# Field-column transposes split over two PSUM banks and two copy engines, with diagonals, picks, gram blocks and top-layer steps rescheduled to match

A Trainium2 kernel in raw Bass, reviewed for correctness before it was run.

## The reference

~~~python
import numpy as np
import jax
import jax.numpy as jnp
def _softmax(x, axis=-1):
    return jax.nn.softmax(x, axis=axis)
def _gelu(x):
    return jax.nn.gelu(x, approximate=True)
def _silu(x):
    return jax.nn.silu(x)
def _sigmoid(x):
    return jax.nn.sigmoid(x)
def _layernorm(x, axis=-1, eps=1e-05):
    m = jnp.mean(x, axis=axis, keepdims=True)
    v = jnp.var(x, axis=axis, keepdims=True)
    return (x - m) / jnp.sqrt(v + eps)
def _scatter_add(tgt, idx, src, axis=0):
    return tgt.at[idx].add(src)
def _segment_sum(src, seg, n):
    return jax.ops.segment_sum(src, seg, n)
kernel_name = 'mk_dlrm_tower_d1_rec_r8_4de1dd'
def setup_inputs(seed: int=0):
    np.random.seed(seed)
    _w = jnp.asarray
    def _rec_inputs():
        import jax
        import jax.numpy as jnp
        _tk = jax.random.key(seed)
        dense_ctx = jax.random.normal(jax.random.fold_in(_tk, 190), (1024, 16), jnp.float32)
        ids = jnp.stack([jax.random.randint(jax.random.fold_in(_tk, 200 + f), (1024,), 0, v, jnp.int32) for f, v in enumerate([1000, 125000, 12500, 12500, 125000, 1250, 1000, 12500, 12500, 125000, 125000, 12500, 1000, 1250, 1000, 125000, 125000, 1250, 12500, 12500, 1250, 1250, 1250, 12500, 1250, 125000, 125000, 125000, 12500, 1250, 12500, 125000, 1000, 1000, 1250, 12500, 125000, 125000, 1000])], axis=1)
        tbl_0 = 0.05 * jax.random.normal(jax.random.fold_in(_tk, 500 + 0), (1000, 16), jnp.float32)
        tbl_1 = 0.05 * jax.random.normal(jax.random.fold_in(_tk, 500 + 1), (125000, 16), jnp.float32)
        tbl_2 = 0.05 * jax.random.normal(jax.random.fold_in(_tk, 500 + 2), (12500, 16), jnp.float32)
        tbl_3 = 0.05 * jax.random.normal(jax.random.fold_in(_tk, 500 + 3), (12500, 16), jnp.float32)
        tbl_4 = 0.05 * jax.random.normal(jax.random.fold_in(_tk, 500 + 4), (125000, 16), jnp.float32)
        tbl_5 = 0.05 * jax.random.normal(jax.random.fold_in(_tk, 500 + 5), (1250, 16), jnp.float32)
        tbl_6 = 0.05 * jax.random.normal(jax.random.fold_in(_tk, 500 + 6), (1000, 16), jnp.float32)
        tbl_7 = 0.05 * jax.random.normal(jax.random.fold_in(_tk, 500 + 7), (12500, 16), jnp.float32)
        tbl_8 = 0.05 * jax.random.normal(jax.random.fold_in(_tk, 500 + 8), (12500, 16), jnp.float32)
        tbl_9 = 0.05 * jax.random.normal(jax.random.fold_in(_tk, 500 + 9), (125000, 16), jnp.float32)
        tbl_10 = 0.05 * jax.random.normal(jax.random.fold_in(_tk, 500 + 10), (125000, 16), jnp.float32)
        tbl_11 = 0.05 * jax.random.normal(jax.random.fold_in(_tk, 500 + 11), (12500, 16), jnp.float32)
        tbl_12 = 0.05 * jax.random.normal(jax.random.fold_in(_tk, 500 + 12), (1000, 16), jnp.float32)
        tbl_13 = 0.05 * jax.random.normal(jax.random.fold_in(_tk, 500 + 13), (1250, 16), jnp.float32)
        tbl_14 = 0.05 * jax.random.normal(jax.random.fold_in(_tk, 500 + 14), (1000, 16), jnp.float32)
        tbl_15 = 0.05 * jax.random.normal(jax.random.fold_in(_tk, 500 + 15), (125000, 16), jnp.float32)
        tbl_16 = 0.05 * jax.random.normal(jax.random.fold_in(_tk, 500 + 16), (125000, 16), jnp.float32)
        tbl_17 = 0.05 * jax.random.normal(jax.random.fold_in(_tk, 500 + 17), (1250, 16), jnp.float32)
        tbl_18 = 0.05 * jax.random.normal(jax.random.fold_in(_tk, 500 + 18), (12500, 16), jnp.float32)
        tbl_19 = 0.05 * jax.random.normal(jax.random.fold_in(_tk, 500 + 19), (12500, 16), jnp.float32)
        tbl_20 = 0.05 * jax.random.normal(jax.random.fold_in(_tk, 500 + 20), (1250, 16), jnp.float32)
        tbl_21 = 0.05 * jax.random.normal(jax.random.fold_in(_tk, 500 + 21), (1250, 16), jnp.float32)
        tbl_22 = 0.05 * jax.random.normal(jax.random.fold_in(_tk, 500 + 22), (1250, 16), jnp.float32)
        tbl_23 = 0.05 * jax.random.normal(jax.random.fold_in(_tk, 500 + 23), (12500, 16), jnp.float32)
        tbl_24 = 0.05 * jax.random.normal(jax.random.fold_in(_tk, 500 + 24), (1250, 16), jnp.float32)
        tbl_25 = 0.05 * jax.random.normal(jax.random.fold_in(_tk, 500 + 25), (125000, 16), jnp.float32)
        tbl_26 = 0.05 * jax.random.normal(jax.random.fold_in(_tk, 500 + 26), (125000, 16), jnp.float32)
        tbl_27 = 0.05 * jax.random.normal(jax.random.fold_in(_tk, 500 + 27), (125000, 16), jnp.float32)
        tbl_28 = 0.05 * jax.random.normal(jax.random.fold_in(_tk, 500 + 28), (12500, 16), jnp.float32)
        tbl_29 = 0.05 * jax.random.normal(jax.random.fold_in(_tk, 500 + 29), (1250, 16), jnp.float32)
        tbl_30 = 0.05 * jax.random.normal(jax.random.fold_in(_tk, 500 + 30), (12500, 16), jnp.float32)
        tbl_31 = 0.05 * jax.random.normal(jax.random.fold_in(_tk, 500 + 31), (125000, 16), jnp.float32)
        tbl_32 = 0.05 * jax.random.normal(jax.random.fold_in(_tk, 500 + 32), (1000, 16), jnp.float32)
        tbl_33 = 0.05 * jax.random.normal(jax.random.fold_in(_tk, 500 + 33), (1000, 16), jnp.float32)
        tbl_34 = 0.05 * jax.random.normal(jax.random.fold_in(_tk, 500 + 34), (1250, 16), jnp.float32)
        tbl_35 = 0.05 * jax.random.normal(jax.random.fold_in(_tk, 500 + 35), (12500, 16), jnp.float32)
        tbl_36 = 0.05 * jax.random.normal(jax.random.fold_in(_tk, 500 + 36), (125000, 16), jnp.float32)
        tbl_37 = 0.05 * jax.random.normal(jax.random.fold_in(_tk, 500 + 37), (125000, 16), jnp.float32)
        tbl_38 = 0.05 * jax.random.normal(jax.random.fold_in(_tk, 500 + 38), (1000, 16), jnp.float32)
        _rk = jax.random.fold_in(_tk, 7)
        W_top1 = 0.0606339 * jax.random.normal(jax.random.fold_in(_tk, 801), (272, 512), jnp.float32)
        W_top2 = 0.0441942 * jax.random.normal(jax.random.fold_in(_tk, 802), (512, 256), jnp.float32)
        W_top3 = 0.0625 * jax.random.normal(jax.random.fold_in(_tk, 803), (256, 1), jnp.float32)
        b_top1 = jnp.zeros((512,), jnp.float32)
        b_top2 = jnp.zeros((256,), jnp.float32)
        return (dense_ctx, ids, tbl_0, tbl_1, tbl_2, tbl_3, tbl_4, tbl_5, tbl_6, tbl_7, tbl_8, tbl_9, tbl_10, tbl_11, tbl_12, tbl_13, tbl_14, tbl_15, tbl_16, tbl_17, tbl_18, tbl_19, tbl_20, tbl_21, tbl_22, tbl_23, tbl_24, tbl_25, tbl_26, tbl_27, tbl_28, tbl_29, tbl_30, tbl_31, tbl_32, tbl_33, tbl_34, tbl_35, tbl_36, tbl_37, tbl_38, W_top1, b_top1, W_top2, b_top2, W_top3)
    dense_ctx, ids, tbl_0, tbl_1, tbl_2, tbl_3, tbl_4, tbl_5, tbl_6, tbl_7, tbl_8, tbl_9, tbl_10, tbl_11, tbl_12, tbl_13, tbl_14, tbl_15, tbl_16, tbl_17, tbl_18, tbl_19, tbl_20, tbl_21, tbl_22, tbl_23, tbl_24, tbl_25, tbl_26, tbl_27, tbl_28, tbl_29, tbl_30, tbl_31, tbl_32, tbl_33, tbl_34, tbl_35, tbl_36, tbl_37, tbl_38, W_top1, b_top1, W_top2, b_top2, W_top3 = _rec_inputs()
    def _L0_rec_setup():
        import jax, jax.numpy as jnp
        import numpy as np
        NUM_FIELD = 39
        CIN_SIZE = [128, 128]
        EMBED_DIM = 16
        BATCH = 256
        key = jax.random.key(seed)
        k1, k2, k3 = jax.random.split(key, 3)
        x_emb = jax.random.normal(k1, (BATCH, NUM_FIELD, EMBED_DIM), dtype=jnp.float32)
        W0 = jax.random.normal(k2, (CIN_SIZE[0], NUM_FIELD * NUM_FIELD), dtype=jnp.float32) * 0.02
        W1 = jax.random.normal(k3, (CIN_SIZE[1], CIN_SIZE[0] * NUM_FIELD), dtype=jnp.float32) * 0.02
        return {'x_emb': x_emb, 'W0': W0, 'W1': W1}
    _L0_rec_all = _L0_rec_setup()
    _L0_rec_in = {k: v for k, v in _L0_rec_all.items() if k in ('W0', 'W1')}
    del _L0_rec_all
    return {'dense_ctx': dense_ctx, 'ids': ids, 'tbl_0': tbl_0, 'tbl_1': tbl_1, 'tbl_2': tbl_2, 'tbl_3': tbl_3, 'tbl_4': tbl_4, 'tbl_5': tbl_5, 'tbl_6': tbl_6, 'tbl_7': tbl_7, 'tbl_8': tbl_8, 'tbl_9': tbl_9, 'tbl_10': tbl_10, 'tbl_11': tbl_11, 'tbl_12': tbl_12, 'tbl_13': tbl_13, 'tbl_14': tbl_14, 'tbl_15': tbl_15, 'tbl_16': tbl_16, 'tbl_17': tbl_17, 'tbl_18': tbl_18, 'tbl_19': tbl_19, 'tbl_20': tbl_20, 'tbl_21': tbl_21, 'tbl_22': tbl_22, 'tbl_23': tbl_23, 'tbl_24': tbl_24, 'tbl_25': tbl_25, 'tbl_26': tbl_26, 'tbl_27': tbl_27, 'tbl_28': tbl_28, 'tbl_29': tbl_29, 'tbl_30': tbl_30, 'tbl_31': tbl_31, 'tbl_32': tbl_32, 'tbl_33': tbl_33, 'tbl_34': tbl_34, 'tbl_35': tbl_35, 'tbl_36': tbl_36, 'tbl_37': tbl_37, 'tbl_38': tbl_38, 'W_top1': W_top1, 'b_top1': b_top1, 'W_top2': W_top2, 'b_top2': b_top2, 'W_top3': W_top3, 'L0_rec_W0': _L0_rec_in['W0'], 'L0_rec_W1': _L0_rec_in['W1']}
def reference(dense_ctx, ids, tbl_0, tbl_1, tbl_2, tbl_3, tbl_4, tbl_5, tbl_6, tbl_7, tbl_8, tbl_9, tbl_10, tbl_11, tbl_12, tbl_13, tbl_14, tbl_15, tbl_16, tbl_17, tbl_18, tbl_19, tbl_20, tbl_21, tbl_22, tbl_23, tbl_24, tbl_25, tbl_26, tbl_27, tbl_28, tbl_29, tbl_30, tbl_31, tbl_32, tbl_33, tbl_34, tbl_35, tbl_36, tbl_37, tbl_38, W_top1, b_top1, W_top2, b_top2, W_top3, L0_rec_W0, L0_rec_W1):
    import jax
    import jax.numpy as jnp
    def _L0_rec_ref(x_emb, W0, W1):
        import jax, jax.numpy as jnp
        import numpy as np
        NUM_FIELD = 39
        CIN_SIZE = [128, 128]
        EMBED_DIM = 16
        BATCH = 256
        B, F, D = x_emb.shape
        x = x_emb
        outs = []
        for W in (W0, W1):
            last = x.shape[1]
            inter = (x[:, :, None, :] * x_emb[:, None, :, :]).reshape(B, last * F, D)
            x = jnp.einsum('bid,hi->bhd', inter, W)
            outs.append(x.sum(axis=-1))
        return jnp.concatenate(outs, axis=-1)
    e = jnp.stack([tbl_0[ids[:, 0]], tbl_1[ids[:, 1]], tbl_2[ids[:, 2]], tbl_3[ids[:, 3]], tbl_4[ids[:, 4]], tbl_5[ids[:, 5]], tbl_6[ids[:, 6]], tbl_7[ids[:, 7]], tbl_8[ids[:, 8]], tbl_9[ids[:, 9]], tbl_10[ids[:, 10]], tbl_11[ids[:, 11]], tbl_12[ids[:, 12]], tbl_13[ids[:, 13]], tbl_14[ids[:, 14]], tbl_15[ids[:, 15]], tbl_16[ids[:, 16]], tbl_17[ids[:, 17]], tbl_18[ids[:, 18]], tbl_19[ids[:, 19]], tbl_20[ids[:, 20]], tbl_21[ids[:, 21]], tbl_22[ids[:, 22]], tbl_23[ids[:, 23]], tbl_24[ids[:, 24]], tbl_25[ids[:, 25]], tbl_26[ids[:, 26]], tbl_27[ids[:, 27]], tbl_28[ids[:, 28]], tbl_29[ids[:, 29]], tbl_30[ids[:, 30]], tbl_31[ids[:, 31]], tbl_32[ids[:, 32]], tbl_33[ids[:, 33]], tbl_34[ids[:, 34]], tbl_35[ids[:, 35]], tbl_36[ids[:, 36]], tbl_37[ids[:, 37]], tbl_38[ids[:, 38]]], axis=1)
    z = _L0_rec_ref(e, L0_rec_W0, L0_rec_W1)
    z = z.reshape(z.shape[0], -1)
    h = jnp.concatenate([z, dense_ctx], axis=1)
    h = jnp.maximum(h @ W_top1 + b_top1, 0.0)
    h = jnp.maximum(h @ W_top2 + b_top2, 0.0)
    y = h @ W_top3
    return y
_drawn_inputs = setup_inputs
def setup_inputs(seed=0):
    import zlib
    import numpy as np
    out = dict(_drawn_inputs(seed))
    spreads = {'b_top1': (0.0, 0.1), 'b_top2': (0.0, 0.1)}
    factors = {'tbl_0': 8.0,
     'tbl_1': 8.0,
     'tbl_2': 8.0,
     'tbl_3': 8.0,
     'tbl_4': 8.0,
     'tbl_5': 8.0,
     'tbl_6': 8.0,
     'tbl_7': 8.0,
     'tbl_8': 8.0,
     'tbl_9': 8.0,
     'tbl_10': 8.0,
     'tbl_11': 8.0,
     'tbl_12': 8.0,
     'tbl_13': 8.0,
     'tbl_14': 8.0,
     'tbl_15': 8.0,
     'tbl_16': 8.0,
     'tbl_17': 8.0,
     'tbl_18': 8.0,
     'tbl_19': 8.0,
     'tbl_20': 8.0,
     'tbl_21': 8.0,
     'tbl_22': 8.0,
     'tbl_23': 8.0,
     'tbl_24': 8.0,
     'tbl_25': 8.0,
     'tbl_26': 8.0,
     'tbl_27': 8.0,
     'tbl_28': 8.0,
     'tbl_29': 8.0,
     'tbl_30': 8.0,
     'tbl_31': 8.0,
     'tbl_32': 8.0,
     'tbl_33': 8.0,
     'tbl_34': 8.0,
     'tbl_35': 8.0,
     'tbl_36': 8.0,
     'tbl_37': 8.0,
     'tbl_38': 8.0,
     'L0_rec_W1': 8.0}
    for name, (base, spread) in spreads.items():
        noise = np.random.default_rng([zlib.crc32(name.encode()), seed]).standard_normal(out[name].shape)
        drawn = base * np.exp(spread * noise) if base else spread * noise
        out[name] = jnp.asarray(drawn.astype(out[name].dtype))
    for name, factor in factors.items():
        out[name] = (out[name] * factor).astype(out[name].dtype)
    return out
~~~

## The kernel before

This version passed the check below.

~~~python
from contextlib import ExitStack
import concourse.bass as bass
from concourse import mybir
F32 = mybir.dt.float32
BF16 = mybir.dt.bfloat16
I32 = mybir.dt.int32
ALU = mybir.AluOpType
ACT = mybir.ActivationFunctionType
P = 128
FIELDS = 39
WIDTH = 16
BATCH = 1024
TILES = BATCH // P
CHUNKS = 4
CB = P // CHUNKS
COLS = WIDTH * CB
BLOCKS = 4
BB = CB // BLOCKS
PARTS = 3
R = 3
GROUPS = 7
PAIRS = R * FIELDS
GROUP_ROWS = [PAIRS] * 6 + [2 * FIELDS]
ITEMS = 1 + GROUPS
PF = PARTS * FIELDS
J = FIELDS + 1
H = 128
HID1, HID2 = 512, 256
M1, M2 = HID1 // P, HID2 // P
HALF = WIDTH // 2
C_PICK = 0
C_SPREAD = C_PICK + ITEMS * PAIRS
C_IDENT = C_SPREAD + J
C_MASK = C_IDENT + P
C_ALL = C_MASK + BB
def build(nc, ids, tables, consts, w0a, w0b, w1, dense, wt1, wtd, b1, wt2, b2, wt3, out):
    with ExitStack() as ctx:
        def sb(name, shape, dt=F32):
            return ctx.enter_context(nc.sbuf_tensor(name, shape, dt))
        def pb(name):
            return ctx.enter_context(nc.psum_tensor(name, [P, 512], F32))
        def sem(name):
            return ctx.enter_context(nc.semaphore(name))
        ids_sb = sb("ids_sb", [P, TILES, FIELDS], I32)
        rows_now = sb("rows_now", [P, FIELDS], I32)
        consts_sb = sb("consts_sb", [P, C_ALL])
        consts_bf = sb("consts_bf", [P, C_MASK], BF16)
        emb = sb("emb", [P, FIELDS, WIDTH])
        rest = sb("rest", [P, FIELDS, WIDTH])
        parts = sb("parts", [P, PARTS, FIELDS, WIDTH], BF16)
        cols = sb("cols", [P, P, WIDTH], BF16)
        left = sb("left", [P, COLS])
        pairs = sb("pairs", [P, 2, GROUPS, COLS])
        w0 = sb("w0", [P, GROUPS, H])
        w0_other = sb("w0_other", [P, GROUPS, H])
        w1_sb = sb("w1_sb", [P, FIELDS, H])
        spread_e = sb("spread_e", [P, 2, BLOCKS, J, BB])
        x1_sb = sb("x1_sb", [P, BLOCKS, H])
        gram = sb("gram", [P, J, P])
        z2_sb = sb("z2_sb", [P, P])
        dense_sb = sb("dense_sb", [WIDTH, BATCH])
        wtd_sb = sb("wtd_sb", [WIDTH, HID1])
        dense_part = sb("dense_part", [P, M1, BATCH])
        wt1_sb = sb("wt1_sb", [P, 2, HID1])
        b1_sb = sb("b1_sb", [P, M1])
        wt2_sb = sb("wt2_sb", [P, M1, HID2])
        b2_sb = sb("b2_sb", [P, M2])
        wt3_sb = sb("wt3_sb", [P, M2])
        hid1_sum = sb("hid1_sum", [P, M1, P])
        hid1 = sb("hid1", [P, M1, P])
        hid2 = sb("hid2", [P, M2, P])
        y_sb = sb("y_sb", [1, BATCH])
        pick_ps = [pb("pick_ps0"), pb("pick_ps1")]
        x1_ps = [pb("x1_ps0"), pb("x1_ps1")]
        gram_ps = [pb("gram_ps0"), pb("gram_ps1")]
        spread_ps = pb("spread_ps")
        misc_ps = pb("misc_ps")
        ids_loaded = sem("ids_loaded")
        consts_loaded = sem("consts_loaded")
        dense_loaded = sem("dense_loaded")
        w0_loaded = sem("w0_loaded")
        w1_loaded = sem("w1_loaded")
        mlp_loaded = sem("mlp_loaded")
        constants_ready = sem("constants_ready")
        w0_ready = sem("w0_ready")
        dense_done = sem("dense_done")
        dense_copied = sem("dense_copied")
        rows_ready = sem("rows_ready")
        rows_seen = sem("rows_seen")
        gathered = sem("gathered")
        split_step = sem("split_step")
        split_done = sem("split_done")
        turned = sem("turned")
        cols_copied = sem("cols_copied")
        picked = sem("picked")
        left_copied = sem("left_copied")
        pairs_done = sem("pairs_done")
        spread_done = sem("spread_done")
        diag_done = sem("diag_done")
        x1_done = sem("x1_done")
        x1_copied = sem("x1_copied")
        gram_done = sem("gram_done")
        gram_copied = sem("gram_copied")
        z2_done = sem("z2_done")
        z2_copied = sem("z2_copied")
        hid1_done = sem("hid1_done")
        hid1_added = sem("hid1_added")
        hid1_ready = sem("hid1_ready")
        hid2_done = sem("hid2_done")
        hid2_ready = sem("hid2_ready")
        score_done = sem("score_done")
        score_copied = sem("score_copied")
        stored = sem("stored")
        block = ctx.enter_context(nc.Block())
        @block.sync
        def _(sp):
            sp.dma_start(ids_sb[:], ids).then_inc(ids_loaded, 16)
            sp.dma_start(consts_sb[:], consts).then_inc(consts_loaded, 16)
            for dst, src in ((dense_sb[:], dense), (wtd_sb[:], wtd), (b1_sb[:], b1)):
                sp.dma_start(dst, src).then_inc(dense_loaded, 16)
            for dst, src in ((w0[0:PAIRS], w0a), (w0_other[0:PAIRS], w0b)):
                sp.dma_start(dst, src).then_inc(w0_loaded, 16)
            sp.dma_start(w1_sb[:], w1).then_inc(w1_loaded, 16)
            for dst, src in ((wt1_sb[:], wt1), (wt2_sb[:], wt2), (b2_sb[:], b2), (wt3_sb[:], wt3)):
                sp.dma_start(dst, src).then_inc(mlp_loaded, 16)
            sp.wait_ge(score_copied, TILES)
            sp.dma_start(out, y_sb[:]).then_inc(stored, 16)
            sp.wait_ge(stored, 16)
        @block.gpsimd
        def _(pool):
            def gather(k):
                nc.gpsimd.tensor_copy(rows_now[:], ids_sb[:, bass.ds(k, 1), :]).then_inc(rows_ready, 1)
                pool.wait_ge(rows_ready, k + 1)
                pool.sem_inc(rows_seen, 1)
                for f in range(FIELDS):
                    pool.indirect_dma_start(
                        out=emb[:, f, :], out_offset=None, in_=tables[f],
                        in_offset=bass.IndirectOffsetOnAxis(ap=rows_now[:, f:f + 1], axis=0),
                    ).then_inc(gathered, 16)
            pool.wait_ge(ids_loaded, 16)
            gather(0)
            with pool.Fori(1, TILES) as k:
                pool.wait_ge(split_done, k)
                gather(k)
        @block.scalar
        def _(act):
            def copy_dense():
                act.wait_ge(dense_loaded, 48)
                for n in range(2 * M1):
                    m, half = n // 2, n % 2
                    act.wait_ge(dense_done, n + 1)
                    nc.scalar.activation(dense_part[:, m, half * 512:half * 512 + 512], x1_ps[n % 2][:],
                                         ACT.Identity, bias=b1_sb[:, m:m + 1]).then_inc(dense_copied, 1)
            def copy_cols(k, half):
                act.wait_ge(turned, 2 * k + half + 1)
                nc.scalar.copy(cols[0:PF, :, half * HALF:(half + 1) * HALF],
                               misc_ps[0:PF, :].bitcast(BF16).rearrange("p (d b) -> p b d", b=P)
                               ).then_inc(cols_copied, 1)
            def copy_left(c, first=False):
                act.wait_ge(picked, ITEMS * c + 1)
                if not first:
                    act.wait_ge(pairs_done, GROUPS * c)
                nc.scalar.copy(left[0:PAIRS], pick_ps[0][0:PAIRS]).then_inc(left_copied, 1)
            def copy_x1(c, first=False):
                act.wait_ge(x1_done, c + 1)
                if not first:
                    act.wait_ge(gram_done, BLOCKS * c)
                return c
            def copy_x1_of(bank, c, first=False):
                copy_x1(c, first)
                nc.scalar.copy(x1_sb[:], x1_ps[bank][:].rearrange("p (q i) -> p q i", i=H)
                               ).then_inc(x1_copied, 1)
            def copy_gram(k, s, q):
                act.wait_ge(gram_done, BLOCKS * (CHUNKS * k + s) + q + 1)
                b = s * CB + q * BB
                nc.scalar.copy(gram[:, :, b:b + BB],
                               gram_ps[q % 2][:, 0:J * BB].rearrange("p (j b) -> p j b", b=BB)
                               ).then_inc(gram_copied, 1)
            def copy_z2(k):
                act.wait_ge(z2_done, k + 1)
                nc.scalar.copy(z2_sb[:], misc_ps[:, 0:P]).then_inc(z2_copied, 1)
            def relu_hid2(k, first=False):
                act.wait_ge(hid2_done, k + 1)
                if not first:
                    act.wait_ge(score_done, k)
                for m in range(M2):
                    nc.scalar.activation(hid2[:, m, :], misc_ps[:, m * P:(m + 1) * P], ACT.Relu,
                                         bias=b2_sb[:, m:m + 1]).then_inc(hid2_ready, 1)
            def copy_score(k):
                act.wait_ge(score_done, k + 1)
                nc.scalar.copy(y_sb[:, bass.ds(k * P, P)], misc_ps[0:1, 0:P]).then_inc(score_copied, 1)
            def tile(k, first=False, second=False, last=False):
                for s in range(CHUNKS):
                    c = CHUNKS * k + s
                    grams = not (first and s == 0)
                    gk, gs = (k - 1, CHUNKS - 1) if s == 0 else (k, s - 1)
                    if grams:
                        copy_x1_of(gs % 2, c - 1, first=first and s == 1)
                    if s == 2 and not first:
                        relu_hid2(k - 1, first=second)
                    if s == 1 and not first:
                        act.wait_ge(hid1_done, k)
                    if s < 3:
                        copy_left(c + 1)
                        for q in range(BLOCKS) if grams else ():
                            copy_gram(gk, gs, q)
                            if s == 2 and q == 2 and not first:
                                copy_score(k - 1)
                        if s == 0 and not first:
                            copy_z2(k - 1)
                    elif last:
                        for q in range(BLOCKS):
                            copy_gram(gk, gs, q)
                    else:
                        copy_cols(k + 1, 0)
                        copy_gram(gk, gs, 0)
                        copy_cols(k + 1, 1)
                        copy_gram(gk, gs, 1)
                        copy_left(c + 1)
                        copy_gram(gk, gs, 2)
                        copy_gram(gk, gs, 3)
            copy_dense()
            act.wait_ge(constants_ready, 3)
            copy_cols(0, 0)
            copy_cols(0, 1)
            copy_left(0, first=True)
            act.wait_ge(mlp_loaded, 64)
            tile(0, first=True)
            tile(1, second=True)
            with act.Fori(2, TILES - 1) as k:
                tile(k)
            tile(TILES - 1, last=True)
            end = TILES - 1
            copy_x1_of((CHUNKS - 1) % 2, CHUNKS * TILES - 1)
            for q in range(BLOCKS):
                copy_gram(end, CHUNKS - 1, q)
            copy_z2(end)
            relu_hid2(end)
            copy_score(end)
        @block.vector
        def _(dve):
            def split(k, first=False):
                dve.wait_ge(gathered, 16 * FIELDS * (k + 1))
                if not first:
                    dve.wait_ge(turned, 2 * k)
                nc.vector.tensor_copy(parts[:, 0], emb[:]).then_inc(split_step, 1)
                dve.wait_ge(split_step, 3 * k + 1)
                nc.vector.tensor_tensor(rest[:], emb[:], parts[:, 0], ALU.subtract).then_inc(split_step, 1)
                dve.wait_ge(split_step, 3 * k + 2)
                nc.vector.tensor_copy(parts[:, 1], rest[:]).then_inc(split_step, 1)
                dve.wait_ge(split_step, 3 * k + 3)
                nc.vector.tensor_tensor(parts[:, 2], rest[:], parts[:, 1], ALU.subtract).then_inc(split_done, 1)
            def multiply(c, buf, g):
                dve.wait_ge(picked, ITEMS * c + g + 2)
                n = GROUP_ROWS[g]
                nc.vector.tensor_tensor(pairs[0:n, buf, g, :], pick_ps[(g + 1) % 2][0:n], left[0:n], ALU.mult
                                        ).then_inc(pairs_done, 1)
            def diagonal(c, buf, first=False):
                dve.wait_ge(spread_done, c + 1)
                if not first:
                    dve.wait_ge(gram_done, BLOCKS * (c - 1))
                e = spread_ps[:, 0:BLOCKS * J].rearrange("p (q j) -> p q j", j=J)
                nc.vector.tensor_tensor(
                    spread_e[:, buf], e[:, :, :, None].to_broadcast([P, BLOCKS, J, BB]),
                    consts_sb[:, None, None, C_MASK:C_ALL].to_broadcast([P, BLOCKS, J, BB]),
                    ALU.mult).then_inc(diag_done, 1)
            def hidden1(k, first=False):
                dve.wait_ge(hid1_done, k + 1)
                nc.vector.tensor_tensor(hid1_sum[:], misc_ps[:].rearrange("p (m b) -> p m b", b=P),
                                        dense_part[:, :, bass.ds(k * P, P)], ALU.add).then_inc(hid1_added, 1)
                dve.wait_ge(hid1_added, k + 1)
                if not first:
                    dve.wait_ge(hid2_done, k)
                nc.vector.tensor_scalar(hid1[:], hid1_sum[:], 0.0, None, ALU.max).then_inc(hid1_ready, 1)
            def chunk(c, buf, early=False, between=None):
                if not early:
                    dve.wait_ge(x1_done, c - 1)
                dve.wait_ge(left_copied, c + 1)
                for g in range(GROUPS):
                    multiply(c, buf, g)
                    if g == 0 and between is not None:
                        between()
                    if g == 2:
                        diagonal(c, buf, first=early)
            def tile(k, first=False, second=False, last=False):
                for s in range(CHUNKS):
                    if s == 3 and last:
                        break
                    mlp = None
                    if s == 1 and not first:
                        def mlp():
                            hidden1(k - 1, first=second)
                    chunk(CHUNKS * k + s + 1, (s + 1) % 2, early=first and s == 0, between=mlp)
                    if s == 2 and not last:
                        split(k + 1)
            dve.wait_ge(consts_loaded, 16)
            nc.vector.tensor_copy(consts_bf[:], consts_sb[:, 0:C_MASK]).then_inc(constants_ready, 1)
            nc.vector.memset(cols[96:P], 1.0).then_inc(constants_ready, 2)
            dve.wait_ge(w0_loaded, 32)
            nc.vector.tensor_tensor(w0[0:PAIRS], w0[0:PAIRS], w0_other[0:PAIRS], ALU.add).then_inc(w0_ready, 1)
            split(0, first=True)
            chunk(0, 0, early=True)
            tile(0, first=True)
            dve.wait_ge(dense_copied, 2 * M1)
            tile(1, second=True)
            with dve.Fori(2, TILES - 1) as k:
                tile(k)
            tile(TILES - 1, last=True)
            hidden1(TILES - 1)
        @block.tensor
        def _(pe):
            def dense_products():
                pe.wait_ge(dense_loaded, 48)
                for n in range(2 * M1):
                    m, half = n // 2, n % 2
                    if n >= 2:
                        pe.wait_ge(dense_copied, n - 1)
                    nc.tensor.matmul(x1_ps[n % 2][:], wtd_sb[:, m * P:(m + 1) * P],
                                     dense_sb[:, half * 512:half * 512 + 512],
                                     start=True, stop=True).then_inc(dense_done, 1)
            def turn(k, half, first=False, free=None):
                if half == 0:
                    pe.wait_ge(split_done, k + 1)
                    if free is not None:
                        pe.wait_ge(score_copied, free)
                else:
                    pe.wait_ge(cols_copied, 2 * k + 1)
                out_ps = misc_ps[0:PF, :].bitcast(BF16)
                for n in range(HALF):
                    mm = nc.tensor.transpose(out_ps[:, n * P:(n + 1) * P],
                                             parts[:, :, :, half * HALF + n].rearrange("p a f -> p (a f)"),
                                             consts_bf[:, C_IDENT:C_IDENT + P])
                mm.then_inc(turned, 1)
            def spread(k, s, c, first=False):
                if s == 0:
                    pe.wait_ge(cols_copied, 2 * (k + 1))
                if not first:
                    pe.wait_ge(diag_done, c)
                for q in range(BLOCKS):
                    b = s * CB + q * BB
                    mm = nc.tensor.matmul(spread_ps[:, q * J:(q + 1) * J], cols[0:PF + 1, b:b + BB, :].rearrange("p b d -> p (b d)"),
                                          consts_bf[0:PF + 1, C_SPREAD:C_SPREAD + J], start=True, stop=True)
                mm.then_inc(spread_done, 1)
            def pick(s, c, m, first=False):
                if m == 0 and not first:
                    pe.wait_ge(pairs_done, GROUPS * c - 1)
                if m == 1 and not first:
                    pe.wait_ge(pairs_done, GROUPS * c)
                if m == 2:
                    pe.wait_ge(left_copied, c + 1)
                if m >= 3:
                    pe.wait_ge(pairs_done, GROUPS * c + m - 2)
                n = PAIRS if m == 0 else GROUP_ROWS[m - 1]
                at = C_PICK + m * PAIRS
                nc.tensor.matmul(pick_ps[m % 2][0:n, :], consts_bf[0:PF, at:at + n],
                                 cols[0:PF, s * CB:(s + 1) * CB, :], start=True, stop=True).then_inc(picked, 1)
            def sum_pairs(c, buf, g, early=False):
                if g == 0:
                    pe.wait_ge(pairs_done, GROUPS * c + 2)
                    if not early:
                        pe.wait_ge(x1_copied, c - 1)
                if g == 2:
                    pe.wait_ge(pairs_done, GROUPS * c + 4)
                if g == 4:
                    pe.wait_ge(pairs_done, GROUPS * c + 7)
                n = GROUP_ROWS[g]
                for q in range(BLOCKS):
                    mm = nc.tensor.matmul(x1_ps[buf][:, q * H:(q + 1) * H],
                                          pairs[0:n, buf, g, q * P:(q + 1) * P], w0[0:n, g, :],
                                          start=(g == 0 and q == 0), stop=(g == GROUPS - 1),
                                          skip_group_check=True)
                if g == GROUPS - 1:
                    mm.then_inc(x1_done, 1)
            def gram_block(c, buf, q, early=False):
                if q == 0:
                    pe.wait_ge(x1_copied, c + 1)
                    pe.wait_ge(diag_done, c + 1)
                if not (early and q < 2):
                    pe.wait_ge(gram_copied, BLOCKS * c + q - 1)
                nc.tensor.matmul(gram_ps[q % 2][:, 0:J * BB], x1_sb[:, q, :],
                                 spread_e[:, buf, q].rearrange("p j b -> p (j b)"),
                                 start=True, stop=True).then_inc(gram_done, 1)
            def second_layer(k):
                pe.wait_ge(gram_copied, CHUNKS * BLOCKS * (k + 1))
                for j in range(FIELDS):
                    mm = nc.tensor.matmul(misc_ps[:, 0:P], w1_sb[:, j, :], gram[:, j, :],
                                          start=(j == 0), stop=(j == FIELDS - 1))
                mm.then_inc(z2_done, 1)
            def mlp1(k):
                pe.wait_ge(z2_copied, k + 1)
                for m in range(M1):
                    at = misc_ps[:, m * P:(m + 1) * P]
                    nc.tensor.matmul(at, wt1_sb[:, 0, m * P:(m + 1) * P], gram[:, FIELDS, :], start=True, stop=False)
                    mm = nc.tensor.matmul(at, wt1_sb[:, 1, m * P:(m + 1) * P], z2_sb[:], start=False, stop=True)
                mm.then_inc(hid1_done, 1)
            def mlp2(k):
                pe.wait_ge(hid1_ready, k + 1)
                for m in range(M2):
                    for n in range(M1):
                        mm = nc.tensor.matmul(misc_ps[:, m * P:(m + 1) * P], wt2_sb[:, n, m * P:(m + 1) * P],
                                              hid1[:, n, :], start=(n == 0), stop=(n == M1 - 1))
                mm.then_inc(hid2_done, 1)
            def mlp3(k):
                pe.wait_ge(hid2_ready, M2 * (k + 1))
                for n in range(M2):
                    mm = nc.tensor.matmul(misc_ps[0:1, 0:P], wt3_sb[:, n:n + 1], hid2[:, n, :],
                                          start=(n == 0), stop=(n == M2 - 1))
                mm.then_inc(score_done, 1)
            def tile(k, first=False, second=False, last=False):
                for s in range(CHUNKS):
                    c = CHUNKS * k + s
                    buf, nbuf = s % 2, (s + 1) % 2
                    nk, ns = (k + 1, 0) if s == CHUNKS - 1 else (k, s + 1)
                    grams = not (first and s == 0)
                    prepare = not (last and s == CHUNKS - 1)
                    for g in range(GROUPS):
                        sum_pairs(c, buf, g, early=first and s < 2)
                        if s < CHUNKS - 1:
                            if g == 0:
                                spread(nk, ns, c + 1)
                                pick(ns, c + 1, 0)
                                pick(ns, c + 1, 1)
                            else:
                                pick(ns, c + 1, g + 1)
                            if grams and 1 <= g <= BLOCKS:
                                gram_block(c - 1, nbuf, g - 1, early=first and s == 1)
                        else:
                            if g < 2 and prepare:
                                turn(nk, g, free=None if first else k)
                            if g == 1:
                                gram_block(c - 1, nbuf, 0)
                            if g == 2:
                                gram_block(c - 1, nbuf, 1)
                                if prepare:
                                    spread(nk, ns, c + 1)
                                    pick(ns, c + 1, 0)
                                    pick(ns, c + 1, 1)
                            if g == 3:
                                gram_block(c - 1, nbuf, 2)
                            if g == 4:
                                gram_block(c - 1, nbuf, 3)
                            if g >= 3 and prepare:
                                for m in {3: (2,), 4: (3, 4), 5: (5, 6), 6: (7,)}[g]:
                                    pick(ns, c + 1, m)
                        if not first:
                            if s == 1 and g == 0:
                                mlp1(k - 1)
                            if s == 2 and g == 4:
                                mlp3(k - 1)
                    if not first:
                        if s == 0:
                            second_layer(k - 1)
                        if s == 1:
                            mlp2(k - 1)
            dense_products()
            pe.wait_ge(constants_ready, 3)
            pe.wait_ge(dense_copied, 2 * M1)
            turn(0, 0)
            turn(0, 1)
            spread(0, 0, 0, first=True)
            for m in range(ITEMS):
                pick(0, 0, m, first=True)
            pe.wait_ge(w0_ready, 1)
            tile(0, first=True)
            pe.wait_ge(w1_loaded, 16)
            pe.wait_ge(mlp_loaded, 64)
            tile(1, second=True)
            with pe.Fori(2, TILES - 1) as k:
                tile(k)
            tile(TILES - 1, last=True)
            end = TILES - 1
            for q in range(BLOCKS):
                gram_block(CHUNKS * TILES - 1, (CHUNKS - 1) % 2, q)
            second_layer(end)
            mlp1(end)
            mlp2(end)
            mlp3(end)
def constants():
    import numpy as np
    c = np.zeros((P, C_ALL), np.float32)
    for part in range(PARTS):
        for r in range(R):
            for k in range(FIELDS):
                c[part * FIELDS + (k - r) % FIELDS, C_PICK + r * FIELDS + k] = 1
                for g in range(GROUPS):
                    c[part * FIELDS + (k + R * g) % FIELDS, C_PICK + (g + 1) * PAIRS + r * FIELDS + k] = 1
        for j in range(FIELDS):
            c[part * FIELDS + j, C_SPREAD + j] = 1
    c[PF, C_SPREAD + FIELDS] = 1
    c[:, C_IDENT:C_IDENT + P] = np.eye(P)
    for p in range(P):
        c[p, C_MASK + p // WIDTH] = 1
    return c
def pair_fields():
    import numpy as np
    r = np.arange(PAIRS) // FIELDS
    k = np.arange(PAIRS) % FIELDS
    g = np.arange(GROUPS)[:, None]
    return np.broadcast_to((k - r) % FIELDS, (GROUPS, PAIRS)), (k + R * g) % FIELDS
def kernel(**inputs):
    import numpy as np
    import concourse.bacc as bacc
    from concourse.bass_utils import run_bass_kernel_spmd
    x = {n: np.asarray(a) for n, a in inputs.items()}
    lf, rt = pair_fields()
    used = np.arange(PAIRS)[None, :] < np.array(GROUP_ROWS)[:, None]
    w = x["L0_rec_W0"].reshape(H, FIELDS, FIELDS)
    w0a = np.where(used[:, :, None], w[:, lf, rt].transpose(1, 2, 0), np.float32(0)).transpose(1, 0, 2)
    w0b = np.where((used & (lf != rt))[:, :, None], w[:, rt, lf].transpose(1, 2, 0), np.float32(0)).transpose(1, 0, 2)
    arrays = {
        "ids": x["ids"].reshape(TILES, P, FIELDS).transpose(1, 0, 2),
        **{f"tbl_{f}": x[f"tbl_{f}"] for f in range(FIELDS)},
        "consts": constants(),
        "w0a": w0a,
        "w0b": w0b,
        "w1": x["L0_rec_W1"].reshape(H, H, FIELDS).transpose(1, 2, 0),
        "dense": x["dense_ctx"].T,
        "wt1": x["W_top1"][0:2 * H].reshape(2, H, HID1).transpose(1, 0, 2),
        "wtd": x["W_top1"][2 * H:],
        "b1": x["b_top1"].reshape(M1, P).T,
        "wt2": x["W_top2"].reshape(M1, P, HID2).transpose(1, 0, 2),
        "b2": x["b_top2"].reshape(M2, P).T,
        "wt3": x["W_top3"].reshape(M2, P).T,
    }
    nc = bacc.Bacc("TRN2", target_bir_lowering=False, num_devices=1)
    aps = {}
    for name, a in arrays.items():
        arrays[name] = np.ascontiguousarray(a)
        aps[name] = nc.dram_tensor(f"{name}_dram", a.shape, mybir.dt.from_np(a.dtype), kind="ExternalInput").ap()
    out = nc.dram_tensor("y_dram", (1, BATCH), F32, kind="ExternalOutput").ap()
    build(nc, aps["ids"], [aps[f"tbl_{f}"] for f in range(FIELDS)],
          *[aps[n] for n in ("consts", "w0a", "w0b", "w1", "dense", "wt1", "wtd", "b1", "wt2", "b2", "wt3")], out)
    r = run_bass_kernel_spmd(nc, [{f"{n}_dram": a for n, a in arrays.items()}], core_ids=[0])
    return r.results[0]["y_dram"].reshape(BATCH, 1)
~~~

## The change

The two halves of each tile's transposed embeddings now land in separate PSUM banks, `spread_ps` and `misc_ps`. ScalarE evacuates one and VectorE the other, so the second transpose no longer waits for the first copy. The diagonal step moves to the end of each chunk, and the picks follow one table per chunk. The second and third top layers run later in the tile, with new waits that hand `misc_ps` from one user to the next.

~~~diff
--- before.py
+++ after.py
@@ -91,8 +91,9 @@
         split_step = sem("split_step")
         split_done = sem("split_done")
         turned = sem("turned")
         cols_copied = sem("cols_copied")
+        cols_copied_2 = sem("cols_copied_2")
         picked = sem("picked")
         left_copied = sem("left_copied")
         pairs_done = sem("pairs_done")
         spread_done = sem("spread_done")
@@ -111,8 +112,10 @@
         score_done = sem("score_done")
         score_copied = sem("score_copied")
         stored = sem("stored")
         block = ctx.enter_context(nc.Block())
+        def turned_view(bank):
+            return bank[0:PF, :].bitcast(BF16).rearrange("p (d b) -> p b d", b=P)
         @block.sync
         def _(sp):
             sp.dma_start(ids_sb[:], ids).then_inc(ids_loaded, 16)
             sp.dma_start(consts_sb[:], consts).then_inc(consts_loaded, 16)
@@ -150,13 +153,11 @@
                     m, half = n // 2, n % 2
                     act.wait_ge(dense_done, n + 1)
                     nc.scalar.activation(dense_part[:, m, half * 512:half * 512 + 512], x1_ps[n % 2][:],
                                          ACT.Identity, bias=b1_sb[:, m:m + 1]).then_inc(dense_copied, 1)
-            def copy_cols(k, half):
-                act.wait_ge(turned, 2 * k + half + 1)
-                nc.scalar.copy(cols[0:PF, :, half * HALF:(half + 1) * HALF],
-                               misc_ps[0:PF, :].bitcast(BF16).rearrange("p (d b) -> p b d", b=P)
-                               ).then_inc(cols_copied, 1)
+            def copy_cols(k):
+                act.wait_ge(turned, 2 * k + 1)
+                nc.scalar.copy(cols[0:PF, :, 0:HALF], turned_view(spread_ps)).then_inc(cols_copied, 1)
             def copy_left(c, first=False):
                 act.wait_ge(picked, ITEMS * c + 1)
                 if not first:
                     act.wait_ge(pairs_done, GROUPS * c)
@@ -195,35 +196,33 @@
                     grams = not (first and s == 0)
                     gk, gs = (k - 1, CHUNKS - 1) if s == 0 else (k, s - 1)
                     if grams:
                         copy_x1_of(gs % 2, c - 1, first=first and s == 1)
-                    if s == 2 and not first:
-                        relu_hid2(k - 1, first=second)
                     if s == 1 and not first:
                         act.wait_ge(hid1_done, k)
                     if s < 3:
                         copy_left(c + 1)
                         for q in range(BLOCKS) if grams else ():
                             copy_gram(gk, gs, q)
                             if s == 2 and q == 2 and not first:
-                                copy_score(k - 1)
+                                relu_hid2(k - 1, first=second)
                         if s == 0 and not first:
                             copy_z2(k - 1)
                     elif last:
                         for q in range(BLOCKS):
                             copy_gram(gk, gs, q)
                     else:
-                        copy_cols(k + 1, 0)
+                        copy_cols(k + 1)
                         copy_gram(gk, gs, 0)
-                        copy_cols(k + 1, 1)
+                        copy_left(c + 1)
                         copy_gram(gk, gs, 1)
-                        copy_left(c + 1)
                         copy_gram(gk, gs, 2)
                         copy_gram(gk, gs, 3)
+                    if s == 3 and not first:
+                        copy_score(k - 1)
             copy_dense()
             act.wait_ge(constants_ready, 3)
-            copy_cols(0, 0)
-            copy_cols(0, 1)
+            copy_cols(0)
             copy_left(0, first=True)
             act.wait_ge(mlp_loaded, 64)
             tile(0, first=True)
             tile(1, second=True)
@@ -249,8 +248,11 @@
                 dve.wait_ge(split_step, 3 * k + 2)
                 nc.vector.tensor_copy(parts[:, 1], rest[:]).then_inc(split_step, 1)
                 dve.wait_ge(split_step, 3 * k + 3)
                 nc.vector.tensor_tensor(parts[:, 2], rest[:], parts[:, 1], ALU.subtract).then_inc(split_done, 1)
+            def copy_cols(k):
+                dve.wait_ge(turned, 2 * k + 2)
+                nc.vector.tensor_copy(cols[0:PF, :, HALF:WIDTH], turned_view(misc_ps)).then_inc(cols_copied_2, 1)
             def multiply(c, buf, g):
                 dve.wait_ge(picked, ITEMS * c + g + 2)
                 n = GROUP_ROWS[g]
                 nc.vector.tensor_tensor(pairs[0:n, buf, g, :], pick_ps[(g + 1) % 2][0:n], left[0:n], ALU.mult
@@ -279,28 +281,31 @@
                 for g in range(GROUPS):
                     multiply(c, buf, g)
                     if g == 0 and between is not None:
                         between()
-                    if g == 2:
-                        diagonal(c, buf, first=early)
             def tile(k, first=False, second=False, last=False):
                 for s in range(CHUNKS):
                     if s == 3 and last:
                         break
+                    if s == 3:
+                        copy_cols(k + 1)
                     mlp = None
                     if s == 1 and not first:
                         def mlp():
                             hidden1(k - 1, first=second)
                     chunk(CHUNKS * k + s + 1, (s + 1) % 2, early=first and s == 0, between=mlp)
                     if s == 2 and not last:
                         split(k + 1)
+                    diagonal(CHUNKS * k + s + 1, (s + 1) % 2, first=first and s == 0)
             dve.wait_ge(consts_loaded, 16)
             nc.vector.tensor_copy(consts_bf[:], consts_sb[:, 0:C_MASK]).then_inc(constants_ready, 1)
             nc.vector.memset(cols[96:P], 1.0).then_inc(constants_ready, 2)
             dve.wait_ge(w0_loaded, 32)
             nc.vector.tensor_tensor(w0[0:PAIRS], w0[0:PAIRS], w0_other[0:PAIRS], ALU.add).then_inc(w0_ready, 1)
             split(0, first=True)
+            copy_cols(0)
             chunk(0, 0, early=True)
+            diagonal(0, 0, first=True)
             tile(0, first=True)
             dve.wait_ge(dense_copied, 2 * M1)
             tile(1, second=True)
             with dve.Fori(2, TILES - 1) as k:
@@ -317,24 +322,25 @@
                         pe.wait_ge(dense_copied, n - 1)
                     nc.tensor.matmul(x1_ps[n % 2][:], wtd_sb[:, m * P:(m + 1) * P],
                                      dense_sb[:, half * 512:half * 512 + 512],
                                      start=True, stop=True).then_inc(dense_done, 1)
-            def turn(k, half, first=False, free=None):
+            def turn(k, half, first=False, used=None):
                 if half == 0:
                     pe.wait_ge(split_done, k + 1)
-                    if free is not None:
-                        pe.wait_ge(score_copied, free)
-                else:
-                    pe.wait_ge(cols_copied, 2 * k + 1)
-                out_ps = misc_ps[0:PF, :].bitcast(BF16)
+                    if not first:
+                        pe.wait_ge(diag_done, CHUNKS * k)
+                elif used is not None:
+                    pe.wait_ge(hid2_ready, M2 * used)
+                out_ps = (spread_ps, misc_ps)[half][0:PF, :].bitcast(BF16)
                 for n in range(HALF):
                     mm = nc.tensor.transpose(out_ps[:, n * P:(n + 1) * P],
                                              parts[:, :, :, half * HALF + n].rearrange("p a f -> p (a f)"),
                                              consts_bf[:, C_IDENT:C_IDENT + P])
                 mm.then_inc(turned, 1)
             def spread(k, s, c, first=False):
                 if s == 0:
-                    pe.wait_ge(cols_copied, 2 * (k + 1))
+                    pe.wait_ge(cols_copied, k + 1)
+                    pe.wait_ge(cols_copied_2, k + 1)
                 if not first:
                     pe.wait_ge(diag_done, c)
                 for q in range(BLOCKS):
                     b = s * CB + q * BB
@@ -379,9 +385,11 @@
                     pe.wait_ge(gram_copied, BLOCKS * c + q - 1)
                 nc.tensor.matmul(gram_ps[q % 2][:, 0:J * BB], x1_sb[:, q, :],
                                  spread_e[:, buf, q].rearrange("p j b -> p (j b)"),
                                  start=True, stop=True).then_inc(gram_done, 1)
-            def second_layer(k):
+            def second_layer(k, first=False):
+                if not first:
+                    pe.wait_ge(score_copied, k)
                 pe.wait_ge(gram_copied, CHUNKS * BLOCKS * (k + 1))
                 for j in range(FIELDS):
                     mm = nc.tensor.matmul(misc_ps[:, 0:P], w1_sb[:, j, :], gram[:, j, :],
                                           start=(j == 0), stop=(j == FIELDS - 1))
@@ -405,8 +413,11 @@
                 for n in range(M2):
                     mm = nc.tensor.matmul(misc_ps[0:1, 0:P], wt3_sb[:, n:n + 1], hid2[:, n, :],
                                           start=(n == 0), stop=(n == M2 - 1))
                 mm.then_inc(score_done, 1)
+            early_picks = {0: (0, 1), 1: (2,), 2: (3, 4), 3: (5, 6), 4: (7,)}
+            late_picks = {2: (0, 1), 3: (2,), 4: (3, 4), 5: (5, 6), 6: (7,)}
+            picks = [early_picks] * (CHUNKS - 1) + [late_picks]
             def tile(k, first=False, second=False, last=False):
                 for s in range(CHUNKS):
                     c = CHUNKS * k + s
                     buf, nbuf = s % 2, (s + 1) % 2
@@ -414,49 +425,30 @@
                     grams = not (first and s == 0)
                     prepare = not (last and s == CHUNKS - 1)
                     for g in range(GROUPS):
                         sum_pairs(c, buf, g, early=first and s < 2)
-                        if s < CHUNKS - 1:
-                            if g == 0:
-                                spread(nk, ns, c + 1)
-                                pick(ns, c + 1, 0)
-                                pick(ns, c + 1, 1)
-                            else:
-                                pick(ns, c + 1, g + 1)
-                            if grams and 1 <= g <= BLOCKS:
-                                gram_block(c - 1, nbuf, g - 1, early=first and s == 1)
-                        else:
-                            if g < 2 and prepare:
-                                turn(nk, g, free=None if first else k)
-                            if g == 1:
-                                gram_block(c - 1, nbuf, 0)
-                            if g == 2:
-                                gram_block(c - 1, nbuf, 1)
-                                if prepare:
-                                    spread(nk, ns, c + 1)
-                                    pick(ns, c + 1, 0)
-                                    pick(ns, c + 1, 1)
-                            if g == 3:
-                                gram_block(c - 1, nbuf, 2)
-                            if g == 4:
-                                gram_block(c - 1, nbuf, 3)
-                            if g >= 3 and prepare:
-                                for m in {3: (2,), 4: (3, 4), 5: (5, 6), 6: (7,)}[g]:
-                                    pick(ns, c + 1, m)
+                        if s == CHUNKS - 1 and prepare and g < 2:
+                            turn(nk, g, used=None if first else k)
+                        if grams and 1 <= g <= BLOCKS:
+                            gram_block(c - 1, nbuf, g - 1, early=first and s == 1)
+                        if prepare and g in picks[s]:
+                            if 0 in picks[s][g]:
+                                spread(nk, ns, c + 1, first=False)
+                            for m in picks[s][g]:
+                                pick(ns, c + 1, m)
                         if not first:
                             if s == 1 and g == 0:
                                 mlp1(k - 1)
-                            if s == 2 and g == 4:
+                            if s == 2 and g == 2:
+                                mlp2(k - 1)
+                            if s == 3 and g == 4:
                                 mlp3(k - 1)
-                    if not first:
-                        if s == 0:
-                            second_layer(k - 1)
-                        if s == 1:
-                            mlp2(k - 1)
+                    if not first and s == 0:
+                        second_layer(k - 1, first=second)
             dense_products()
             pe.wait_ge(constants_ready, 3)
             pe.wait_ge(dense_copied, 2 * M1)
-            turn(0, 0)
+            turn(0, 0, first=True)
             turn(0, 1)
             spread(0, 0, 0, first=True)
             for m in range(ITEMS):
                 pick(0, 0, m, first=True)
~~~

## The check

The check is the build for the chip, then a run in the instruction-level simulator with its race detector on. The run must end, and the outputs must be finite and agree with the reference within bounds. The ways it can end:

A. it passes
B. a data race: two accesses to the same memory (SBUF, PSUM or DRAM) that nothing orders, a PSUM bank conflict among them
C. a semaphore race: a wait that different increments can meet, or an increment or clear that is not ordered with a wait and can change what the wait sees
D. deadlock or hang: instructions wait on each other for ever, whether the build finds the cycle, the simulator stops, or the run times out
E. NaN or inf turns up in an output or on the way
F. wrong values: finite, but they differ from the reference by more than the check allows
G. a read of memory that was never written or still holds another tile's data, or an access out of bounds
H. the build refuses the kernel: no space, an operand or instruction that the hardware rules do not allow, or a check of the builder such as low-precision accumulation
I. the chip stops the program with an error

## The review, before the run

**`misc_ps` (highest risk, five users rearranged).** In tile k, PE writes it in this order.
- `second_layer(k-1)` waits `score_copied >= k-1`, so `copy_score(k-2)` from the previous tile's s=3 has finished. Tile 1 skips this wait, but `turn(1,1)` was already drained: `spread` for chunk 4 waited `cols_copied_2 >= 2`.
- `mlp1(k-1)` waits `z2_copied >= k`.
- `mlp2(k-1)`, now at s=2 g=2, waits `hid1_ready >= k`, which follows `hidden1`'s PSUM read.
- `turn(k+1,1)` waits `hid2_ready >= M2 * used` = 2k, so both relus of tiles 0..k-1 are done.
- `mlp3(k-1)` at s=3 g=4 has no direct wait on VectorE's `copy_cols(k+1)`. PE has already run `spread` at g=2, which waits `cols_copied_2 >= k+2`. The last tile has no turn, and `hid2_ready >= 14` covers it.

At the end, `second_layer(7)` waits for seven scores, and tiles 1..7 supply `copy_score(0..6)`. The total is 8, as the final store needs.

**`spread_ps`.** `turn(k+1,0)` waits `diag_done >= 4(k+1)`, so diagonal 4k+3 has read the bank. ACT reads after `turned >= 2k+3`. `spread(4k+4)` overwrites only after `cols_copied >= k+2`. Its first matmuls use `start=True`, so the transpose leaves nothing behind. ACT and VectorE never read one bank together, which the Trainium skill's PSUM page forbids even for two reads.

**`cols`.** Earlier PE reads of tile k finish before the transposes that raise `turned`. New reads follow `spread`'s two waits. VectorE's memset of rows 96..127 precedes its own `copy_cols(0)` through `constants_ready`, PE and `turned`. Row 117 keeps its 1.0.

ACT writes `0:HALF` and VectorE `HALF:WIDTH` at the same time. The bytes are disjoint but interleave in 16-byte runs. This is the least trusted place: only a detector that used bounding ranges would object.

**Deadlock, moved diagonal.** VectorE runs chunk(c), then diagonal(c), with `split(k+1)` between them at s=2.
- Diagonal(c) needs `spread_done >= c+1`, issued in PE chunk c-1, and `gram_done >= 4(c-1)`, finished by g=4 of PE chunk c-1. Neither needs diagonal(c).
- PE's `spread(c+1)` and `gram_block(c)` come later.
- At s=3, `copy_cols(k+1)` needs both turns. These need `split(k+1)`, diagonal 4k+3 and the relu of k-1, all earlier.

**Deadlock, ACT order.**
- At s=2, the relu follows `copy_gram` q=2 (PE g=3), while `mlp2` is at g=2. Gram block 3 needs only q=1 copied.
- At s=3, `copy_left(c+1)` follows `copy_gram` 0 (PE g=1) and needs pick 0 (g=2). Pick 2 at g=3 then gets its `left_copied`.
- `copy_score(k-1)` comes last and needs `mlp3` at g=4.

**Picks.** Each table issues 0..7 once. Pick m≥3 needs multiply m-3, whose item m-2 was issued earlier. Picks 3 and 4 share a step, but pick 4 needs only multiply 1 on item 2, issued a step before. Seven multiplies and eight picks per chunk match the waits.

**Other buffers, safe.**
- `spread_e`: rewritten after gram block c-2.
- `gram` and `z2_sb`: still guarded by ACT's `hid1_done` wait at s=1.
- `hid1`: `hid2_done`. `hid2`: `score_done`.
- `parts`: `turned >= 2k`.
- `pairs`: `x1_done >= c-1`.
- `x1_ps` and `gram_ps`: rules unchanged; `early` covers only first uses.

**Semaphores.** `cols_copied` and `cols_copied_2` each have one producer and rise once per tile. Splitting them avoids a wait that either engine could satisfy.

**Shapes and numerics.** A turn fills 8×128 bf16, exactly one 2 KiB bank. The view [117,128,8] matches each half of `cols`. The PSUM page allows VectorE bf16 reads of PSUM. Copies are bf16 to bf16, so values do not change.

Chances: A 87%, B 6%, C 1%, D 3%, E 0.5%, F 1%, G 0.5%, H 0.8%, I 0.2%.

Forecast: A.

## The result

The version passed the check.

## Why

The result is a pass. The order can be read from the code; only the complete version was run after the change, so every slip below is not run.

**`misc_ps`, the bank with most users.** In tile k, PE writes it in the order `second_layer(k-1)`, `mlp1(k-1)`, `mlp2(k-1)`, `turn(k+1,1)`, `mlp3(k-1)`. Each write follows the read of the one before.
- `second_layer` has `pe.wait_ge(score_copied, k)`. Called with k-1, it waits for `copy_score(k-2)`, the last line of ACT's tile k-1. Tile 1 may skip it: no score exists yet, and the `spread` for chunk 4 has waited for `cols_copied_2 >= 2`.
- `mlp1` waits for `z2_copied`. `mlp2` waits for `hid1_ready`, which comes after VectorE has read the bank.
- `turn` has `pe.wait_ge(hid2_ready, M2 * used)`, which is 2k: both relus of tile k-1 have read the bank.
- `mlp3` comes at g=4, after the `spread` at g=2 waited for `cols_copied_2 >= k+2`. The last tile has no turn; there `hid2_ready >= 14` does it.

Without the `score_copied` wait, `second_layer` would have no direct wait on the ScalarE read of the score; it would rest on its `gram_copied` wait, whose last increments come from copies that stand behind that read in ScalarE's queue. A wait on `hid2_ready` set one tile lower would let the transposes overwrite what the relu still reads.

**`spread_ps`, newly shared.** At s=2 VectorE runs the chunk, `split(k+1)`, and then the diagonal of chunk 4k+3. So `split_done` alone does not show that this diagonal has read the bank. `pe.wait_ge(diag_done, CHUNKS * k)`, with the next tile's number, asks for 4(k+1) and does. The call in the loop leaves `first` at its default, so tile 0 waits too. Passing `first=first` there would have dropped that wait for `turn(1,0)`.

**`cols`, two writers.** ScalarE fills `0:HALF` and VectorE `HALF:WIDTH`. The bytes are disjoint, so no order between the writes is needed. PE reads after both `pe.wait_ge(cols_copied, k + 1)` and `pe.wait_ge(cols_copied_2, k + 1)`. With one of them missing, half of the columns could be read too early. Two names also keep one engine's increment from standing in for the other's.

**No cycle from the later diagonal.** On VectorE, diagonal(c) stands after all seven multiplies of chunk c. On PE, its `spread`, the picks those multiplies need, and the gram blocks of c-2 all stand in chunk c-1. PE waits for diagonal(c) only in chunk c, at `spread(c+1)` or the turn, and in chunk c+1 (after the tiles for the last chunk), at `gram_block(c)`. Up to and including diagonal(c), VectorE therefore needs no PE instruction that stands behind PE's wait for that diagonal.

**No cycle on ScalarE.** At s=2 the relu stands after the gram copy q=2. PE issues `mlp2` at g=2 and that gram block at g=3; block 3 needs only the copy of q=1. At s=3 `copy_left` stands after gram copy 0, whose block is at g=1; pick 0 is at g=2, and pick 2, which needs `left_copied`, is at g=3.

**Counts.** `turned` reaches 16; each column semaphore reaches 8. Scores are copied in tiles 1 to 7 and once after them: 8, as the store asks.

The pass does not show the time gained. It also does not show whether the two column copies overlapped in time, or how finely the race detector compares strided writes.

## On a chip

By the PSUM page of the Trainium skill, two engines in one bank and 32-partition quadrant at once raise an error and can damage data, so `misc_ps` and `spread_ps` rest on the semaphore order read from the code. Nothing shown measures ScalarE and VectorE writing interleaved 16-byte runs of one SBUF tensor together, and no chip run is shown.

## The review in hindsight

The forecast was right. The deciding step was to list the writers of `misc_ps` in PE order and name a wait for each handover, including the indirect one: `mlp3(k-1)` has no direct wait on VectorE's `copy_cols(k+1)`, but "PE has already run `spread` at g=2". It treated the exceptions separately, tile 1 without `score_copied` and the last tile without a turn.

It placed the moved diagonal between its needs in PE chunk c-1 and PE's waits on it afterwards, which closed the deadlock question for that step. For `spread_ps` it gave the right count, 4(k+1), but did not say why `split_done` could not replace it: the diagonal of chunk 4k+3 now stands behind the split on VectorE.

Its least trusted place, the interleaved halves of `cols`, caused no report. The disjoint bytes it pointed out are reason enough; the pass does not tell how the detector compares ranges.

## What to carry to other kernels

When a PSUM bank gets a new user, write down all its users in the issue order of the writing engine, and name for each handover the wait that follows the last read, with its count in the first, second and last trip. A wait may be indirect, through an earlier instruction of the same queue, but then that instruction must exist in every trip that has the handover. When a step moves later on one engine, check again which semaphores still imply that it has finished, and that nothing it needs stands behind a wait for it. When one copy is split over two engines, give each its own semaphore and let the reader wait for both.
